# A change to a kernel

A Trainium2 kernel in raw Bass. Each change is traced through the code before it is run; then its result is given, and at the end why.

## The inputs

From the reference program:

~~~python
kernel_name = 'mk_early_fusion_embed_d1_tok_img256_r4_73974f'
~~~

The reference program's inputs, by name, type and shape:

~~~text
x: float32 [64, 64, 64, 3]
x_txt: int32 [64, 77]
L0_tok_fc0_w: float32 [3, 32]
L0_tok_fc0_b: float32 [32]
L0_tok_ln0_g: float32 [32]
L0_tok_ln0_b: float32 [32]
L0_tok_w1r: float32 [4, 32, 32, 12, 12]
L0_tok_w1i: float32 [4, 32, 32, 12, 12]
L0_tok_w2r: float32 [4, 32, 32, 12, 12]
L0_tok_w2i: float32 [4, 32, 32, 12, 12]
L0_tok_conv_w: float32 [4, 32, 32]
L0_tok_conv_b: float32 [4, 32]
L0_tok_ln_g: float32 [4, 32]
L0_tok_ln_b: float32 [4, 32]
L0_tok_fc1_w: float32 [32, 128]
L0_tok_fc1_b: float32 [128]
L0_tok_fc2_w: float32 [128, 64]
L0_tok_fc2_b: float32 [64]
L0_tok_fc3_w: float32 [64, 1]
L0_tok_fc3_b: float32 [1]
L0_txt_token_emb: float32 [8000, 64]
L0_txt_instr_emb: float32 [1024, 64]
L0_txt_arg_emb: float32 [1024, 64]
L0_txt_gamma: float32 [64]
L0_txt_beta: float32 [64]
L0_attn_W_qkv: float32 [192, 64]
L0_attn_W_proj: float32 [64, 64]
L0_attn_b_proj: float32 [64]
L0_attn_temperature: float32 [1]
L0_ffn_route_id: int32 [64]
L0_ffn_Wi: float32 [128, 64]
L0_ffn_bi: float32 [128]
L0_ffn_Wr: float32 [2, 16, 128, 128]
L0_ffn_br: float32 [2, 16, 128]
L0_ffn_Ws: float32 [2, 1, 128, 128]
L0_ffn_bs: float32 [2, 1, 128]
L0_ffn_Wo: float32 [64, 128]
L0_ffn_bo: float32 [64]
~~~

## The kernel

This version passes the check below. Parts that the changes do not touch are left out, as marked.

~~~python
import numpy as np
import concourse.bass as bass
from concourse import mybir
from contextlib import ExitStack, nullcontext
F32 = mybir.dt.float32
I32 = mybir.dt.int32
ALU = mybir.AluOpType
ACT = mybir.ActivationFunctionType
AX = mybir.AxisListType
IMGS, Y, X, C = 64, 64, 64, 32
PAIRS = IMGS // 2
KX, KYH = 12, 12
KY = 2 * KYH
MODES = KYH * KX
LAYERS = 4
CH = C // 2
STEM = 0
COUPLES = PAIRS // 2
TRIG = 2 * KX
EPS = 1e-5
TXT = 77
TOK = Y + TXT
TH = (TXT + 1) // 2
GATHERS = 8
WCH = MODES // COUPLES
ROWBUFS = 6
def at_least(eng, sem, value):
    if isinstance(value, int) and value <= 0:
        return
    eng.wait_ge(sem, value)
def waits_apart(eng, passed):
    eng.sem_inc(passed, 1)
def couple(step, i, per, pairs=2):
    for p in range(pairs):
        for j in range(per):
            step(i, p, j)
def each_step(eng, step, drain, per):
    couple(step, 0, per)
    couple(step, 1, per)
    with eng.Fori(2, COUPLES - 1) as i:
        couple(step, i, per)
    couple(step, COUPLES - 1, per)
    couple(step, COUPLES, per, drain)
def behind(i, p, j, lag, per):
    n, j = divmod(per * p + j - lag, per)
    i, p = i + n // 2, n % 2
    if isinstance(i, int) and not 0 <= i < COUPLES:
        return None
    return i, p, j
def token_network(nc, t, tokens):
    with ExitStack() as ctx:
        def sb(name, shape, dt=F32):
            return ctx.enter_context(nc.sbuf_tensor(name, shape, dt))
        def sem(name):
            return ctx.enter_context(nc.semaphore(name))
        h_dram = nc.dram_tensor("h_scratch", [PAIRS, 128, 16 * 128], F32).ap()
        g_dram = nc.dram_tensor("g_scratch", [KY, 2, IMGS, 2, 6 * CH * 2], F32).ap()
        wsb = sb("wsb", [128, MODES, 2, C])
        xsb = sb("xsb", [128, MODES, IMGS])
        hc = [sb(f"hc{p}", [128, 16, 128]) for p in range(2)]
        ho = [sb(f"ho{h}", [128, 8, 128]) for h in range(2)]
        hp = [sb(f"hp{p}", [128, 2, C, 2, 16]) for p in range(2)]
        zb = [sb(f"zb{p}", [128, 2, 512]) for p in range(2)]
        gin = sb("gin", [128, 4, 2, KX // 2, CH])
        gt = [sb(f"gt{p}", [128, CH, 4, 2, KX // 2]) for p in range(2)]
        asb = [sb(f"asb{p}", [128, 2 * KX, C, 2]) for p in range(2)]
        sq = [sb(f"sq{u}", [128, C + 1, 16]) for u in range(2)]
        sql = [sb(f"sql{u}", [128, 2, C + 1, 8]) for u in range(2)]
        zt = [sb(f"zt{h}", [128, 2, 512]) for h in range(2)]
        var = [sb(f"var{u}", [128, 16]) for u in range(2)]
        rstd = [sb(f"rstd{u}", [128, 16]) for u in range(2)]
        mhalf = sb("mhalf", [128, 16])
        sums, root, inv, step = ([sb(f"{n}{h}", [128, 2, 16]) for h in range(2)] for n in ("sums", "root", "inv", "step"))
        wmean = sb("wmean", [128, WCH, 2])
        gs = [flat[:, 768 * n:768 * n + 768].rearrange("p (g b s a c) -> p g b s a c", g=2, b=2, s=2, c=CH)
              for flat in (*(tile[:].rearrange("p u c v r -> p (u c v r)") for tile in hp), asb[1][:].rearrange("p x c s -> p (x c s)"))
              for n in range(2)]
        xin = [sb(f"xin{p}", [128, 2, 128]) for p in range(2)]
        a1 = sb("a1", [128, 4, 512])
        a2 = [sb(f"a2{k}", [128, 2, 512]) for k in range(2)]
        hst = [wsb[:, 16 * p:16 * p + 16].rearrange("p m s c -> p (m s c)") for p in range(2)]
        ident = sb("ident", [128, 128])
        d1 = sb("d1", [128, 2, 2 * KX, 2])
        cy = sb("cy", [128, KY])
        gbx = sb("gbx", [128, LAYERS, 2, C])
        dyi = sb("dyi", [128, 2, 32])
        ex = sb("ex", [128, 128])
        sgn = sb("sgn", [128, 1])
        side = sb("side", [128, 1])
        cw = sb("cw", [128, LAYERS, 2 * C])
        cwm = sb("cwm", [128, LAYERS, 2])
        cwl = sb("cwl", [128, 2 * C])
        cb = sb("cb", [64, LAYERS, C])
        cbm = sb("cbm", [64, LAYERS])
        f0 = sb("f0", [128, C, 16])
        f0m = sb("f0m", [128, 16])
        lnp = sb("lnp", [128, 2])
        stem_gb = sb("stem_gb", [128, 4])
        fc1 = sb("fc1", [128, 128])
        fc1b = sb("fc1b", [128, 1])
        fc2 = sb("fc2", [128, 64])
        fc2b = sb("fc2b", [128, 1])
        fc3 = sb("fc3", [128, 32])
        fc3b = sb("fc3b", [128, 1])
        state = sb("state", [128, TXT], I32)
        idx = sb("idx", [128, 3, TH], I32)
        emb = sb("emb", [128, TH, 64])
        txt_gb = sb("txt_gb", [128, 2, 64])
        tstat = sb("tstat", [128, TH])
        tmhalf = sb("tmhalf", [128, TH])
        PAD = 64
        add = [a1[:, b, 0:PAD + TXT] for b in range(2)]
        top = [a2[0][:, b, 0:PAD + TXT] for b in range(2)]
        pos, args = a1[:, 0, 256:256 + TXT], a2[0][:, 0, 256:256 + TXT]
        more = sb("more", [128, TH - 25, 64])
        by_row = lambda flat: flat.rearrange("p (a n) -> p a n", n=64)
        a2_rows = [by_row(tile[:].rearrange("p u n -> p (u n)")) for tile in a2]
        rows1 = [(slice(0, C), by_row(a1[:].rearrange("p y n -> p (y n)"))), (slice(C, TH), a2_rows[0][:, 0:TH - C])]
        rows2 = [(slice(0, 9), a2_rows[0][:, 7:16]), (slice(9, 25), a2_rows[1]), (slice(25, TH), more[:])]
        ps = ctx.enter_context(nc.psum_tensor("ps", [128, 8, 512], F32))
        def is_last(s):
            return isinstance(s, int) and s == LAYERS
        def main_ps(s, h, u):
            return ps[:, u if is_last(s) else 2 * h + u, :]
        t_mid, t_last = ps[:, 4, :], ps[:, 2, :]
        z_mid, z_last = [ps[:, 5 + c, :] for c in range(2)], [ps[:, 6 + c, 0:128] for c in range(2)]
        x_ps = ps[:, 6, 0:2 * MODES]
        a_ps = ps[:, 7, 0:8 * TRIG * 2]
        f1_ps, f2_ps, f3_ps = ps[:, 4:8, :], ps[:, 4:6, :], ps[:, 3, :]
        const_in = sem("const_in")
        late_in = sem("late_in")
        xin_ones = sem("xin_ones")
        small_step = sem("small_step")
        passed = sem("passed")
        zeroed = sem("zeroed")
        consts_ready = sem("consts_ready")
        xin_in = [sem(f"xin_in{p}") for p in range(2)]
        w_in = sem("w_in")
        w_mean = sem("w_mean")
        w_sub = sem("w_sub")
        w_cent = sem("w_cent")
        cw_ready = sem("cw_ready")
        main_ready = sem("main_ready")
        sq_ready = sem("sq_ready")
        var_ready = sem("var_ready")
        root_ready = sem("root_ready")
        newton = sem("newton")
        dc_ready = sem("dc_ready")
        rstd_ready = sem("rstd_ready")
        norm_ready = sem("norm_ready")
        gain_ready = sem("gain_ready")
        zt_ready = sem("zt_ready")
# ... lines 153 to 174 left out
        a2_ready = sem("a2_ready")
        f3_psr = sem("f3_psr")
# ... lines 177 to 188 left out
        late_loads = [(dyi, t["dyi"]), (ex, t["ex"]), (sgn, t["sgn"]), (side, t["side"]), (fc1, t["fc1_w"]), (fc1b, t["fc1_b"]),
                      (fc2, t["fc2_w"]), (fc2b, t["fc2_b"]), (fc3, t["fc3_w"]), (fc3b, t["fc3_b"])]
# ... lines 191 to 196 left out
        def where(i, p, h, lag):
            c = behind(i, p, h, lag, 2)
            return c and (2 * c[0] + c[1], c[2])
        def stored(eng, s, e):
            at_least(eng, g_out[e % ROWBUFS], 32 * (KY // 2 // ROWBUFS * (s - 1) + e // ROWBUFS))
# ... lines 202 to 227 left out
        def _(sp):
# ... lines 229 to 257 left out
            def stem_step(i, p, h):
                g = 2 * i + p
                if behind(i, p, h, 0, 2):
                    if p == 0 and h == 0:
                        load_w(0, i)
                    if h == 1 and (nxt := behind(i, p, 0, -4, 2)):
# ... lines 264 to 266 left out
                if c := where(i, p, h, 2):
# ... lines 268 to 286 left out
            def layer_pass(s):
                between(s, False)
                def step(i, p, h):
                    g = 2 * i + p
                    if p == 0 and h == 0 and behind(i, p, h, 0, 2):
                        load_w(s, i)
                    if nxt := where(i, p, h, -2):
# ... lines 294 to 296 left out
                    if h == 1 and behind(i, p, h, 0, 2) and (nxt := where(i, p, 0, -4)):
# ... lines 298 to 300 left out
                    if h == 0:
                        for lag in (3, 2):
                            if c := where(i, p, h, lag):
                                store_h(s, *c)
                each_step(sp, step, 2, 2)
            def last_pass(s):
                between(s, True)
                def step(i, p, h):
                    g = 2 * i + p
                    if behind(i, p, h, 0, 2) and (nxt := where(i, p, h, -4)):
# ... lines 311 to 317 left out
                    if h == 0 and (c := behind(i, p, 1, 4, 2)):
# ... lines 319 to 321 left out
                        for m in range(2):
                            for k in range(2):
                                for u in range(2):
                                    row = 32 * (2 * k + u)
                                    sp.dma_start(
                                        tokens[bass.ds(2 * n + m, 1)].rearrange("a y x -> (a y) x")[0:Y]
                                        .rearrange("(e k u v) x -> k u v e x", k=2, u=2, v=2)[k, u],
                                        hst[c[1]][row:row + 2].rearrange("v (e m x) -> v m e x", m=2, x=64)[:, m]
# ... lines 330 to 342 left out
        def _(pe):
            pe.wait_ge(const_in, NCONST)
            pe.wait_ge(consts_ready, CONSTS)
            def widen_stem(p, i, h):
                q = 2 * (2 * i + p) + h
                at_least(pe, norm_ready, 2 * q - 2)
# ... lines 349 to 403 left out
            def i1_last(b, g, h, e):
                if h == 0 and e == 0:
                    pe.wait_ge(gt_ready, rank(LAYERS, g) - PAIRS + 1)
                if isinstance(g, int):
                    at_least(pe, zl_ready, 8 * g + 4 * h + 2 * e)
# ... lines 409 to 412 left out
            def turn(s, b, g, h, k):
# ... lines 414 to 418 left out
                at_least(pe, hc_ready, n + k)
# ... lines 420 to 431 left out
            def f1(s, b, g, j):
# ... lines 433 to 436 left out
                at_least(pe, a_ready, 4 * rank(s, g) + j)
                for k in range(8):
                    for a in range(2):
                        for u in range(2):
                            row = 64 * a + 32 * u
                            last = nc.tensor.matmul(a_ps[row:row + 32, 2 * TRIG * k:2 * TRIG * k + 2 * TRIG],
                                                    hp[b][:, u, 8 * j + k].rearrange("p v r -> p (v r)"),
                                                    d1[:, a].rearrange("p x s -> p (x s)"),
                                                    start=True, stop=True, tile_position=(0, row))
                last.then_inc(a_psr, 1)
            def f2(s, b, g, m):
                if m == 0:
                    pe.wait_ge(a_ready, 4 * rank(s, g) + 4)
                    at_least(pe, x_ready, rank(s, g))
# ... lines 451 to 458 left out
            def stem():
                def step(i, p, h):
                    old, t = behind(i, p, h, 3, 2), behind(i, p, h, 2, 2)
                    if behind(i, p, h, 0, 2):
# ... lines 463 to 469 left out
                    if c := behind(i, p, h, 5, 2):
# ... lines 471 to 494 left out
                    if old:
                        turn(s, 0, g - 1, 0, 0)
                    if older:
                        with where_older(g):
                            f2(s, 0, g - 2, 1)
                    if old:
                        turn(s, 0, g - 1, 0, 1)
                    if here:
                        widen(s, 0, g, 1)
                        conv(s, 0, g, 1)
                    for j, piece in enumerate(((0, 6), (6, 11), (11, 16), None)):
                        if old:
                            f1(s, 0, g - 1, j)
                        if here and piece:
                            with where_next(g):
                                i1(s, g + 1, *piece)
                step(0)
                with pe.Fori(1, PAIRS) as g:
                    step(g)
                step(PAIRS)
                step(PAIRS + 1)
            def mix(s):
                before = KY // 2 * (s - 1)
                pe.wait_ge(x_ready, PAIRS * s)
                pe.wait_ge(w_cent, COUPLES * s)
                pe.wait_ge(hc_ready, 4 * PAIRS * s)
                waits_apart(pe, passed)
                for e in range(KY // 2):
                    if e >= 4:
                        for b in range(2):
                            pe.wait_ge(gs_ready[b], before + e - 3)
                        waits_apart(pe, passed)
                    for a in range(6):
                        for j in range(2):
                            for b in range(2):
                                k, mode = slice(64 * b, 64 * b + 64), KY * a + 2 * e + j
                                last = nc.tensor.matmul(
                                    ps[64 * j:64 * j + 64, 2 * (e % 4) + b, 64 * a:64 * a + 64],
                                    xsb[k, mode, :], wsb[k, mode].rearrange("k s c -> k (s c)"),
                                    start=True, stop=True, tile_position=(64 * b, 64 * j))
                    last.then_inc(mix_ready, 1)
                for b in range(2):
                    pe.wait_ge(gs_ready[b], KY // 2 * s)
                waits_apart(pe, passed)
            def fc1_rows(g, h, k):
                n = 4 * g + 2 * h + k
                pe.wait_ge(hc_ready, 4 * PAIRS * LAYERS + n + 1)
                at_least(pe, a2_ready, n)
                pe.wait_ge(zl_ready, batches_before(g, h, k))
                for y in range(4):
                    rows = slice(32 * y, 32 * y + 32)
                    last = nc.tensor.matmul(f1_ps[:, y, :], fc1[rows],
                                            ho[h][rows, 4 * k:4 * k + 4, :].rearrange("c a n -> c (a n)"),
                                            start=True, stop=True, tile_position=(32 * y, 0))
                last.then_inc(f1_psr, 1)
            def batches_before(g, h, k):
                n = 8 * g + 4 * h + 2 * k + 16
                return min(n, 8 * PAIRS) if isinstance(n, int) else n
            def fc2_rows(g, h, k):
                n = 4 * g + 2 * h + k
                for u in range(2):
                    pe.wait_ge(a1_ready, 2 * n + u + 1)
                    for v in range(2):
                        last = nc.tensor.matmul(f2_ps[64 * v:64 * v + 64, u, :], fc2[:], a1[:, 2 * u + v, :],
                                                start=True, stop=True, tile_position=(0, 64 * v))
                last.then_inc(f2_psr, 1)
            def fc3_rows(g, h):
                pe.wait_ge(a2_ready, 4 * g + 2 * h + 2)
                at_least(pe, hst_ready, 2 * g + h)
                for k in range(2):
                    for u in range(2):
                        row = 32 * (2 * k + u)
                        last = nc.tensor.matmul(f3_ps[row:row + 32], fc3[:], a2[k][:, u, :],
                                                start=True, stop=True, tile_position=(0, row))
                last.then_inc(f3_psr, 1)
            def loaded_last(b, g):
                return 8 * (g - b) + 16 + 16 * (LAYERS - 1) * PAIRS * (1 - b)
            def last_pass(s):
                def step(i, p, h):
                    g = 2 * i + p
                    heads, c, nxt = where(i, p, h, 2), where(i, p, h, 1), where(i, p, h, -2)
# ... lines 576 to 586 stand in the diff
                            i1_last(1 - p, *nxt, k)
                        if c:
                            turn_last(*c, k)
                each_step(pe, step, 2, 2)
            stem()
            pe.wait_ge(late_in, NLATE)
            pe.wait_ge(dc_ready, 1)
            mix(1)
            with pe.Fori(1, LAYERS) as s:
                i1(s, 0, 0, 16)
                layer(s)
                mix(s + 1)
            for h in range(2):
                for e in range(2):
                    i1_last(0, 0, h, e)
            pe.wait_ge(zl_ready, 8)
            last_pass(LAYERS)
        @block.scalar
        def _(act):
            act.wait_ge(const_in, NCONST)
            act.wait_ge(consts_ready, CONSTS)
            def square(s, g, h, u):
                q = 2 * rank(s, g) + h
                act.wait_ge(main_ready, q + 1)
                at_least(act, var_ready, 2 * q + u - 1)
                if is_last(s):
                    dst = sql[u][:, :, 0:C, :].rearrange("p v c r -> p v (c r)")
                else:
                    dst = sq[u][:, 0:C, :].rearrange("p (v c) n -> p v (c n)", v=2)
                nc.scalar.activation(dst, main_ps(s, h, u).rearrange("p (v n) -> p v n", v=2), ACT.Square
                                     ).then_inc(sq_ready, 1)
            def gelu(s, g, h, u):
                if u == 0 and h == 0:
                    act.wait_ge(a_psr, 4 * rank(s, g))
                if u == 0 and h == 1:
                    act.wait_ge(t_ready, 4 * rank(s, g))
                act.wait_ge(zt_ready, 4 * (rank(s, g) - PAIRS) + 2 * h + u + 1)
                nc.scalar.activation(hp_unit(0, h, u), zt[h][:, u].rearrange("p (n r) -> p n r", r=8), ACT.Gelu
                                     ).then_inc(hp_ready, 1)
            def hc_copy(s, g, h, k):
                if k == 0:
                    at_least(act, h_out[h], 16 * rank(s, g))
                act.wait_ge(t_ready, 4 * rank(s, g) + 2 * h + k + 1)
                dst = ho[h][:, 4 * k:4 * k + 4].rearrange("p a n -> p (a n)")
                if s is STEM:
                    nc.scalar.activation(dst, t_mid, ACT.Identity, bias=stem_gb[:, 1:2], scale=stem_gb[:, 0:1]).then_inc(hc_ready, 1)
                else:
                    nc.scalar.copy(dst, t_mid).then_inc(hc_ready, 1)
            def stem_root(g, h):
                act.wait_ge(var_ready, 4 * g + 2 * h + 2)
                nc.scalar.activation(root[h][:], sums[h][:], ACT.Sqrt).then_inc(root_ready, 1)
            def affine(g, h, k):
                act.wait_ge(t_ready, 4 * rank(LAYERS, g) + 2 * h + k + 1)
                nc.scalar.activation(ho[h][:, 4 * k:4 * k + 4].rearrange("p a n -> p (a n)"), t_last, ACT.Identity,
                                     bias=lnp[:, 1:2], scale=lnp[:, 0:1]).then_inc(hc_ready, 1)
            def a_copy(s, b, g, j):
                act.wait_ge(a_psr, 4 * rank(s, g) + j + 1)
                nc.scalar.copy(asb[b][:, :, 8 * j:8 * j + 8, :].rearrange("p x g s -> p g x s"),
                               a_ps.rearrange("p (g x s) -> p g x s", g=8, s=2)).then_inc(a_ready, 1)
            def z_copy(s, g):
                act.wait_ge(z_psr, rank(s, g) - PAIRS + 1)
                nc.scalar.copy(z_part(zb[0], CH, CH), z_mid[1][0:64 + 2 * TRIG].rearrange("k (c e n) -> k c e n", c=CH, e=2)
                               ).then_inc(zb_ready[1], 1)
            def x_copy(s, g):
                act.wait_ge(x_psr, rank(s, g) + 1)
                dst, src = xsb[:, :, bass.ds(2 * g, 2)], x_ps.rearrange("p (m k) -> p k m", m=2)
                if s is STEM:
                    nc.scalar.activation(dst, src, ACT.Copy, scale=stem_gb[:, 2:3]).then_inc(x_ready, 1)
                else:
                    nc.scalar.copy(dst, src).then_inc(x_ready, 1)
            def coefficients(s, g, n):
                if n == 0:
                    act.wait_ge(gt_in[0], 96 * (rank(s, g) - PAIRS + 1))
                dst, src = gt[0][:, :, :, n, :], gin[:, :, n].rearrange("k m a c -> k c m a")
                if n == 0:
                    nc.scalar.copy(dst, src)
                else:
                    nc.scalar.activation(dst, src, ACT.Copy, scale=side[:]).then_inc(gt_ready, 1)
            def stem():
                def step(i, p, h):
                    g, t, old = 2 * i + p, where(i, p, h, 2), behind(i, p, h, 3, 2)
                    if behind(i, p, h, 0, 2):
                        square(STEM, g, h, 0)
                        square(STEM, g, h, 1)
                    if old:
                        a_copy(STEM, old[1], 2 * old[0] + old[1], 2 * old[2])
                    if t:
                        hc_copy(STEM, *t, 0)
                    if behind(i, p, h, 0, 2):
                        stem_root(g, h)
                    if old:
                        a_copy(STEM, old[1], 2 * old[0] + old[1], 2 * old[2] + 1)
                    if (c := where(i, p, h, 5)) and c[1] == 1:
                        x_copy(STEM, c[0])
                    if t:
                        hc_copy(STEM, *t, 1)
                each_step(act, step, 3, 2)
            def layer(s):
                def even(i, p):
                    here, old, older, nxt = (where(i, p, 0, lag) for lag in (0, 2, 4, -2))
                    if older:
                        hc_copy(s, older[0], 1, 0)
                    if here:
                        square(s, here[0], 0, 0)
                    if older:
                        hc_copy(s, older[0], 1, 1)
                    if here:
                        square(s, here[0], 0, 1)
                    if old:
                        gelu(s, old[0], 1, 0)
                        hc_copy(s, old[0], 0, 0)
                    if here and nxt:
                        coefficients(s, nxt[0], 0)
                    if old:
                        gelu(s, old[0], 1, 1)
                        hc_copy(s, old[0], 0, 1)
                    if older:
                        x_copy(s, older[0])
                    if here and nxt:
                        coefficients(s, nxt[0], 1)
                def odd(i, p):
                    here, old, nxt = (where(i, p, 0, lag) for lag in (0, 2, -2))
                    if here:
                        square(s, here[0], 1, 0)
                        square(s, here[0], 1, 1)
                    if old:
                        for j in range(4):
                            if j == 3 and nxt:
                                z_copy(s, nxt[0])
                            a_copy(s, 0, old[0], j)
                    elif nxt:
                        z_copy(s, nxt[0])
                    if here:
                        gelu(s, here[0], 0, 0)
                        gelu(s, here[0], 0, 1)
                each_step(act, lambda i, p, h: odd(i, p) if h else even(i, p), 2, 2)
            def mix(s):
                for e in range(KY // 2):
                    stored(act, s, e)
                    act.wait_ge(mix_ready, KY // 2 * (s - 1) + e + 1)
                    nc.scalar.copy(gs[e % ROWBUFS][:, :, 1], by_group(ps[:, 2 * (e % 4) + 1, 0:KX * C])).then_inc(gs_ready[1], 1)
                    if e > 0:
                        store_rows(act, s, e - 1, 1)
                store_rows(act, s, KY // 2 - 1, 1)
                all_stored(act, s)
                load_rows(act, 0, 0, 1)
            def conv_weights(s):
                act.wait_ge(main_ready, 2 * PAIRS * s)
                nc.scalar.copy(cwl[:], cw[:, bass.ds(s - 1, 1)].rearrange("p a n -> p (a n)")).then_inc(cw_ready, 1)
            def gelu1(g, h, k):
                act.wait_ge(f1_psr, 4 * g + 2 * h + k + 1)
                for u in range(2):
                    nc.scalar.activation(a1[:, 2 * u:2 * u + 2, :], f1_ps[:, 2 * u:2 * u + 2, :], ACT.Gelu, bias=fc1b[:]
                                         ).then_inc(a1_ready, 1)
            def gelu2(g, h, k):
                act.wait_ge(f2_psr, 4 * g + 2 * h + k + 1)
                at_least(act, f3_psr, 2 * g + h)
                nc.scalar.activation(a2[k][:], f2_ps, ACT.Gelu, bias=fc2b[:]).then_inc(a2_ready, 1)
            def last_pass(s):
                def step(i, p, h):
                    heads, c = where(i, p, h, 2), where(i, p, h, 1)
# ... lines 748 to 754 stand in the diff
                            gelu2(*heads, k)
                        if c:
                            affine(*c, k)
                each_step(act, step, 2, 2)
            stem()
            act.sem_inc(hp_ready, 4 * PAIRS)
            act.wait_ge(late_in, NLATE)
            with act.Fori(1, LAYERS) as s:
                conv_weights(s)
                mix(s)
                for c in range(2):
                    coefficients(s, 0, c)
                z_copy(s, 0)
                layer(s)
            conv_weights(LAYERS)
            mix(LAYERS)
            for h in range(2):
                act.wait_ge(h_out[h], 16 * PAIRS * LAYERS)
            last_pass(LAYERS)
        @block.vector
        def _(dve):
            def text_rows():
                n = 0
                def link(*ins):
                    nonlocal n
                    for x in ins:
                        x.then_inc(scan, 1)
                    n += len(ins)
                    dve.wait_ge(scan, n)
                v = nc.vector
                link(*[v.memset(tile, 0.0) for tile in (*add, *top)], v.memset(idx[:], 0), v.memset(tmhalf[:], -0.5))
                dve.wait_ge(txt_in, 48)
                link(v.tensor_scalar(add[0][:, PAD + 1:], state[:, 0:TXT - 1], 5.0, None, ALU.is_equal))
                link(v.tensor_tensor(top[0][:, PAD:], add[0][:, PAD:], pos, ALU.mult))
                b = 0
                for d in (1, 2, 4, 8, 16, 32, 64):
                    link(v.tensor_tensor(add[1 - b][:, PAD:], add[b][:, PAD:], add[b][:, PAD - d:PAD - d + TXT], ALU.add),
                         v.tensor_tensor(top[1 - b][:, PAD:], top[b][:, PAD:], top[b][:, PAD - d:PAD - d + TXT], ALU.max))
                    b = 1 - b
                link(v.tensor_tensor(args, pos, top[b][:, PAD:], ALU.subtract))
                for half in range(2):
                    k, r, w = TH * half, slice(64 * half, 64 * half + 64), TH if half == 0 else TXT - TH
                    for m, src in enumerate((state[r, k:k + w], add[b][r, PAD + k:PAD + k + w], args[r, k:k + w])):
                        v.tensor_copy(idx[r, m, 0:w], src).then_inc(idx_ready, 1)
            def chained(n):
                def link(*ins):
                    nonlocal n
                    for x in ins:
                        x.then_inc(tnorm, 1)
                    n += len(ins)
                    dve.wait_ge(tnorm, n)
                return link
            def text_sum():
                v, wide, link = nc.vector, [128, TH, 64], chained(0)
                dve.wait_ge(gathered, 16 * 3 * TH)
                for rows in (rows1, rows2):
                    link(*[v.tensor_tensor(emb[:, piece], emb[:, piece], tile, ALU.add) for piece, tile in rows])
                link(v.tensor_reduce(tstat[:], emb[:], axis=AX.X, op=ALU.add))
                link(v.tensor_scalar(tstat[:], tstat[:], 1.0 / 64, None, ALU.mult))
                link(v.tensor_tensor(emb[:], emb[:], tstat[:].unsqueeze(2).to_broadcast(wide), ALU.subtract))
            def text_squares():
                v, link = nc.vector, chained(TNORM - 8)
                link(*[v.tensor_tensor(tile, emb[:, piece], emb[:, piece], ALU.mult) for piece, tile in rows1])
                link(*[v.tensor_reduce(tstat[:, piece], tile, axis=AX.X, op=ALU.add) for piece, tile in rows1])
                link(v.tensor_scalar(tstat[:], tstat[:], 1.0 / 64, EPS, ALU.mult, ALU.add))
            def text_end(n):
                v, wide = nc.vector, [128, TH, 64]
                if n == 0:
# ... lines 823 to 855 left out
            def reduce(s, g, h, u):
                n = 4 * rank(s, g) + 2 * h + u
                dve.wait_ge(sq_ready, n + 1)
                if s is STEM:
                    at_least(dve, root_ready, 2 * g + h - 1)
# ... lines 861 to 863 left out
                at_least(dve, rstd_ready, n - 1)
# ... lines 865 to 869 left out
            def normalise(s, g, h, u):
# ... lines 871 to 876 left out
                else:
                    at_least(dve, hp_ready, n - 3)
# ... lines 879 to 892 left out
            def stem_normalise(b, g, h, u):
                if u == 0:
                    dve.wait_ge(newton, 4 * (2 * g + h) + 4)
                    if h == 0:
                        at_least(dve, a_psr, 4 * (g - 1))
# ... lines 898 to 908 left out
            def bias(s, g, h, u):
# ... lines 910 to 917 left out
            def z_copy_last(b, g, h, e):
                dve.wait_ge(zl_psr, 4 * g + 2 * h + e + 1)
                for c in range(2):
                    nc.vector.tensor_copy(z_part_last(zb[b], CH * c + 8 * h + 4 * e, 4),
                                          z_last[c][0:64 + 2 * TRIG].rearrange("k (c n r) -> k c n r", c=4, r=8)
                                          ).then_inc(zl_ready, 1)
            def coefficients(b, g):
                dve.wait_ge(gt_in[b], 48 * (g - b) + 96 + 96 * (LAYERS - 1) * PAIRS * (1 - b))
                for n in range(2):
                    dst, src = gt[b][:, :, :, n, :], gin[:, :, n].rearrange("k m a c -> k c m a")
                    if n == 0:
                        nc.vector.tensor_copy(dst, src)
                    else:
                        nc.vector.tensor_scalar(dst, src, side[:], None, ALU.mult).then_inc(gt_ready, 1)
            def w_sum(s, i):
                dve.wait_ge(w_in, 16 * (COUPLES * s + i + 1))
                if not (isinstance(i, int) and i == 0 and s is STEM):
                    dve.wait_ge(w_cent, COUPLES * s + i)
                nc.vector.tensor_reduce(wmean[:], wsb[:, bass.ds(i * WCH, WCH)],
                                        axis=AX.X, op=ALU.add).then_inc(w_mean, 1)
            def stem():
                def step(i, p, h):
                    g, old = 2 * i + p, behind(i, p, h, 1, 2)
                    here = behind(i, p, h, 0, 2)
                    if old:
                        o = 2 * old[0] + old[1]
                        stem_scale(o, old[2])
                        for u in range(2):
                            stem_normalise(old[1], o, old[2], u)
                    if here:
                        for u in range(2):
                            reduce(STEM, g, h, u)
                    if p == 0 and h == 1 and here:
                        w_sum(STEM, i)
                for i in range(2):
                    couple(step, i, 2)
                text_rows()
                with dve.Fori(2, COUPLES) as i:
                    couple(step, i, 2)
                couple(step, COUPLES, 2, 3)
            def layer(s):
                def even(i, p):
                    here, old = where(i, p, 0, 0), where(i, p, 0, 1)
                    if old:
                        normalise(s, *old, 0)
                        gain(s, *old, 0)
                        bias(s, *old, 0)
                    if here:
                        reduce(s, *here, 0)
                    if old:
                        normalise(s, *old, 1)
                        gain(s, *old, 1)
                        bias(s, *old, 1)
                    if here:
                        reduce(s, *here, 1)
                def odd(i, p):
                    here, old = where(i, p, 1, 0), where(i, p, 1, 1)
                    if old:
                        normalise(s, *old, 0)
                        gain(s, *old, 0)
                        bias(s, *old, 0)
                    if here:
                        reduce(s, *here, 0)
                    if old:
                        normalise(s, *old, 1)
                    if here:
                        reduce(s, *here, 1)
                    if old:
                        gain(s, *old, 1)
                    if nxt := where(i, p, 0, -2):
                        z_copy(s, nxt[0])
                    if old:
                        bias(s, *old, 1)
                    if here and p == 0:
                        w_sum(s, i)
                each_step(dve, lambda i, p, h: odd(i, p) if h else even(i, p), 2, 2)
            def last_pass(s):
                def step(i, p, h):
# ... lines 996 to 1015 stand in the diff
                        text_end(2)
                each_step(dve, step, 2, 2)
            def out_copy(g, h, b):
                dve.wait_ge(f3_psr, 2 * g + h + 1)
                if h == 0:
                    at_least(dve, tok_out[b], 64 * (g - b))
                nc.vector.tensor_scalar(hst[b][:, 512 * h:512 * h + 512], f3_ps, fc3b[:], None, ALU.add).then_inc(hst_ready, 1)
            def mix(s):
                for e in range(KY // 2):
                    stored(dve, s, e)
                    dve.wait_ge(mix_ready, KY // 2 * (s - 1) + e + 1)
                    copy = nc.vector.tensor_copy(gs[e % ROWBUFS][:, :, 0], by_group(ps[:, 2 * (e % 4), 0:KX * C]))
                    if e == 0:
                        copy.then_inc(gs_part, 1)
                        dve.wait_ge(gs_part, s)
                        dc = gs[0][0:IMGS, :, 0, 0, 0, :]
                        copy = nc.vector.tensor_tensor(dc, dc, cb[:, bass.ds(s - 1, 1), :]
                                                       .rearrange("p a (g c) -> p (a g) c", g=2), ALU.add)
                    copy.then_inc(gs_ready[0], 1)
            stem()
            dve.wait_ge(x_ready, PAIRS)
            nc.vector.tensor_scalar(xsb[:, 0, :], xsb[:, 0, :], stem_gb[:, 3:4], None, ALU.add).then_inc(dc_ready, 1)
            dve.sem_inc(gain_ready, 4 * PAIRS)
            dve.wait_ge(late_in, NLATE)
            mix(1)
            text_sum()
            with dve.Fori(1, LAYERS) as s:
                z_copy(s, 0)
                layer(s)
                mix(s + 1)
            text_squares()
            coefficients(0, 0)
            for h in range(2):
                for e in range(2):
                    z_copy_last(0, 0, h, e)
            coefficients(1, 1)
            last_pass(LAYERS)
        @block.gpsimd
        def _(pool):
            nc.gpsimd.memset(gin[:], 0.0).then_inc(zeroed, 1)
            pool.wait_ge(const_in, NCONST)
            pool.wait_ge(consts_ready, CONSTS)
            def rstds(s, g, h, u):
                pool.wait_ge(var_ready, 4 * rank(s, g) + 2 * h + u + 1)
                nc.gpsimd.tensor_tensor(rstd[u][:], var[u][:], mhalf[:], ALU.pow).then_inc(rstd_ready, 1)
            def w_centre(s, i):
                k = COUPLES * s + i
                chunk = wsb[:, bass.ds(i * WCH, WCH)]
                if s is STEM and isinstance(i, int) and i == 0:
                    pool.wait_ge(late_in, NLATE)
                pool.wait_ge(w_mean, k + 1)
                waits_apart(pool, passed)
                nc.gpsimd.tensor_scalar(wmean[:], wmean[:], 1.0 / C, None, ALU.mult).then_inc(w_sub, 1)
                pool.wait_ge(w_sub, 2 * k + 1)
                nc.gpsimd.tensor_tensor(chunk, chunk, wmean[:].unsqueeze(3).to_broadcast([128, WCH, 2, C]),
                                        ALU.subtract).then_inc(w_sub, 1)
                pool.wait_ge(w_sub, 2 * k + 2)
                waits_apart(pool, passed)
                nc.gpsimd.tensor_tensor(chunk[:, :, 0, :], chunk[:, :, 0, :], sgn[:].unsqueeze(2).to_broadcast([128, WCH, C]),
                                        ALU.mult).then_inc(w_cent, 1)
            def run_pass(s, final=False):
                def step(i, p, h):
                    if behind(i, p, h, 0, 2):
                        for u in range(2):
                            rstds(s, 2 * i + p, h, u)
                        if p == 0 and h == 1 and not final:
                            w_centre(s, i)
                each_step(pool, step, 0, 2)
# ... lines 1084 to 1111 left out
def attention_and_experts(nc, t, tokens, out):
    with ExitStack() as ctx:
        def sb(name, shape, dt=F32):
            return ctx.enter_context(nc.sbuf_tensor(name, shape, dt))
# ... lines 1116 to 1164 left out
        ps = ctx.enter_context(nc.psum_tensor("pst", [128, 8, 512], F32))
# ... lines 1166 to 1222 left out
        def at(i, p, b, lag):
            return behind(i, p, b, lag, 3)
# ... lines 1225 to 1260 left out
        def _(pe):
# ... lines 1262 to 1264 left out
            def front1(i, p):
                g = num(i, p)
                pe.wait_ge(xn_ready, g + 1)
                at_least(pe, h1_ready, g - 2)
# ... lines 1269 to 1272 left out
            def front2(i, p):
                g = num(i, p)
                pe.wait_ge(xT_ready, g + 1)
                at_least(pe, v_ready, g)
# ... lines 1277 to 1286 left out
            def scores(i, p, b):
# ... lines 1288 to 1291 left out
                at_least(pe, sm_ready, k)
# ... lines 1293 to 1300 left out
            def turn(i, p, b):
                k = 3 * num(i, p) + b
                pe.wait_ge(exp_ready, k + 1)
                at_least(pe, pT_ready, k)
# ... lines 1305 to 1308 left out
            def values(i, p, b):
                k = 3 * num(i, p) + b
                pe.wait_ge(pT_ready, k + 1)
                if b == 0:
                    pe.wait_ge(v_ready, num(i, p) + 1)
                    at_least(pe, osb_ready, num(i, p))
# ... lines 1315 to 1334 left out
            def back_y(i, p):
                g = num(i, p)
                pe.wait_ge(yn_ready, g + 1)
                at_least(pe, fin_ready, g)
# ... lines 1339 to 1397 left out
        def _(act):
            act.wait_ge(t_zero, 4)
            act.wait_ge(t_const, 16 * len(loads))
            def xT_copy(i, p):
                g = num(i, p)
                act.wait_ge(xT_psr, g + 1)
                at_least(act, v_psr, g)
# ... lines 1405 to 1407 left out
            def qk_copy(i, p):
                g = num(i, p)
                act.wait_ge(k_psr, g + 1)
                at_least(act, km_ready, 2 * g)
# ... lines 1412 to 1423 left out
            def pT_copy(i, p, b):
                k = 3 * num(i, p) + b
                act.wait_ge(p_psr, k + 1)
                at_least(act, o_psr, k)
# ... lines 1428 to 1434 left out
            def relu_in(i, p):
                act.wait_ge(f_psr, 3 * num(i, p) + 1)
                nc.scalar.activation(ff[0][:].rearrange("k b m n -> k (b m n)"), ff_ps[:, 0:384], ACT.Relu, bias=bi[:]
                                     ).then_inc(f_ready, 1)
            def relu_layer(i, p, l):
                act.wait_ge(f_psr, 3 * num(i, p) + l + 2)
                for m in range(2):
                    last = nc.scalar.activation(ff[l + 1][:, :, m, :], ff_ps[:, 192 * m:192 * m + 192]
                                                .rearrange("k (b n) -> k b n", b=3), ACT.Relu, bias=wc[p][:, l, m, HID:HID + 1])
# ... lines 1444 to 1473 left out
        def _(dve):
# ... lines 1475 to 1502 left out
            def norm1(i, p):
                g = num(i, p)
                dve.wait_ge(xs_in[p], 32 * (i + 1))
                norm(xs[p], xn, xsq, st1, mu1, va1, c1, 1, va1_ready, g,
                     lambda: at_least(dve, xT_psr, g))
            def norm1_end(i, p):
                norm_end(xn, rs1, rs1_ready, xn_ready, num(i, p))
            def with_mask(i, p, b):
                k = 3 * num(i, p) + b
                dve.wait_ge(s_psr, k + 1)
                at_least(dve, p_psr, k - 1)
# ... lines 1514 to 1518 left out
            def row_max(i, p, b):
                k = 3 * num(i, p) + b
                dve.wait_ge(sm_ready, k + 1)
                at_least(dve, sub_ready, k - 1)
                n = (3 * p + b) % 2
                nc.vector.tensor_reduce(mx[n][:], sm[n][:], axis=AX.X, op=ALU.max).then_inc(mx_ready, 1)
            def o_norm(i, p):
# ... lines 1526 to 1530 left out
                at_least(dve, oT_psr, g)
# ... lines 1532 to 1534 left out
            def residual(i, p):
# ... lines 1536 to 1538 left out
                at_least(dve, h1b_ready, g - 1)
# ... lines 1540 to 1542 left out
                norm(h1[p], yn, ysq, st2, mu2, va2, c2, 0, va2_ready, g,
                     lambda: at_least(dve, yT_psr, g))
            def weights(i, p):
                g = num(i, p)
                at_least(dve, y_psr, g - 1)
# ... lines 1548 to 1552 left out
            def final(i, p):
# ... lines 1554 to 1556 left out
                at_least(dve, fin_out[p], 32 * i)
# ... lines 1558 to 1589 left out
        def _(pool):
# ... lines 1591 to 1598 left out
            def keys(i, p, m):
                g = num(i, p)
                if m == 0:
                    pool.wait_ge(k_ready, g + 1)
                    at_least(pool, s_psr, 3 * (g - 1))
# ... lines 1604 to 1611 left out
            def with_bias(i, p):
                g = num(i, p)
                pool.wait_ge(h1_ready, g + 1)
                at_least(pool, fin_ready, g - 1)
# ... lines 1616 to 1636 left out
def layouts(inp):
# ... lines 1638 to 1671 left out
    fc3 = np.zeros((2, 64, 32), np.float32)
    for y in range(2):
        fc3[y, :, y] = f("L0_tok_fc3_w")[:, 0]
    out["fc3_w"] = fc3.reshape(128, 32)
# ... lines 1676 to 1684 left out
    for b_ in range(3):
# ... lines 1686 to 1688 left out
        for m in range(2):
            mask[64 * m:64 * m + BLK, b_] = np.where(far, -1e30, 0)
    out["mask"] = mask
    head = np.where(np.arange(64)[:, None] // HD == np.arange(HEADS), HD ** -0.5, 0)
# ... lines 1693 to 1710 left out
    weight = np.where(kx == 0, 1.0, 2.0)[:, None] / (64 * 64)
# ... lines 1712 to 1739 left out
~~~

## The check

Each version is built for the chip and then run in the instruction-level simulator with its race detector on. The run must end, and the outputs must be finite and agree with the reference within bounds. A version can fail by a data race, a semaphore race, a deadlock, NaN or inf, wrong values, a read of memory that it has not written, or a refusal by the build. The simulator fills memory that was never written with NaN and refuses most reads of bytes that still belong to an earlier tile.

## Change 1, to the kernel above

~~~diff
--- before.py
+++ after.py
@@ -576,11 +576,11 @@
                     for k in range(2):
                         if heads:
                             fc1_rows(*heads, k)
-                        if k == 0 and (d := where(i, p, h, 3)):
-                            fc3_rows(*d)
-                        if k == 1 and behind(i, p, h, 0, 2):
+                        if k == 0 and behind(i, p, h, 0, 2):
                             widen(s, p, g, h)
                             conv(s, p, g, h)
+                        if k == 1 and (d := where(i, p, h, 3)):
+                            fc3_rows(*d)
                         if heads:
                             fc2_rows(*heads, k)
                         if nxt:
@@ -748,7 +748,7 @@
                     for k in range(2):
                         if heads:
                             gelu1(*heads, k)
-                        if k == 1 and behind(i, p, h, 0, 2):
+                        if k == 0 and behind(i, p, h, 0, 2):
                             square(s, 2 * i + p, h, 0)
                             square(s, 2 * i + p, h, 1)
                         if heads:
@@ -996,20 +996,19 @@
                     c, nxt = where(i, p, h, 1), where(i, p, h, -2)
                     if c:
                         normalise(s, *c, 0)
-                    if d := where(i, p, h, 3):
-                        out_copy(*d, 1 - p if h else p)
-                    if c:
                         normalise(s, *c, 1)
-                    if nxt:
-                        z_copy_last(1 - p, *nxt, 0)
-                    if h == 1 and (soon := where(i, p, 0, -4)):
-                        coefficients(p, soon[0])
                     if behind(i, p, h, 0, 2):
                         reduce(s, 2 * i + p, h, 0)
                     if nxt:
-                        z_copy_last(1 - p, *nxt, 1)
+                        z_copy_last(1 - p, *nxt, 0)
                     if behind(i, p, h, 0, 2):
                         reduce(s, 2 * i + p, h, 1)
+                    if h == 1 and (soon := where(i, p, 0, -4)):
+                        coefficients(p, soon[0])
+                    if d := where(i, p, h, 3):
+                        out_copy(*d, 1 - p if h else p)
+                    if nxt:
+                        z_copy_last(1 - p, *nxt, 1)
                     if isinstance(i, int) and i == 1 and p == 0:
                         text_end(h)
                     if isinstance(i, int) and i == 1 and p == 1 and h == 0:
~~~

### Trace

1. Hunks in order.
   - PE `last_pass`: `widen`/`conv` of the current unit (PSUM banks 0 and 1 via `main_ps`) move from k=1 to k=0. `fc3_rows(*d)` (bank 3, `f3_psr`, reads `a2[0]` and `a2[1]`) moves from k=0 to k=1, after `fc1_rows(*heads, 1)`.
   - ACT `last_pass`: the two `square` calls move from k=1 to k=0, between `gelu1(*heads, 0)` and `gelu2(*heads, 0)`.
   - DVE `last_pass`: the order becomes normalise 0 and 1, reduce 0, `z_copy_last` 0, reduce 1, `coefficients`, `out_copy`, `z_copy_last` 1.

2. Unit numbering. With per=2, let q = 2g+h be the unit of a step. `heads` is q-2, `c` is q-1, `nxt` is q+2 and `d` is q-3. At q=3 (i=0, p=1, h=1), `heads` is unit 1 (g=0, h=1) and `d` is unit 0, the first `d` that exists.

3. Conv moved to k=0: can the squares be starved? In step q, PE issues `fc1_rows(heads,0)` and then conv. ACT issues `gelu1(heads,0)` and then `square`, which waits `main_ready >= q+1`. Both queues have the same order here. `square` also waits `at_least(act, var_ready, 2 * q + u - 1)`, at most 2q for u=1; the reduces of units 0..q-1 give 2q. The internal waits of conv are left out. No cycle appears in the printed lines.

4. `zl_ready`: does `fc1_rows` still get its count? `batches_before` is 4(q-2)+2k+16 = 4q+8+2k. Each `z_copy_last` adds 2, and units 0..q+1 are copied before step q, giving 4q+8, which satisfies k=0. For k=1 the need is 4q+10, which requires `z_copy_last(nxt,0)` of this step. On DVE that now follows reduce 0, which needs `square` u=0, which needs the k=0 conv. PE issues that conv and `i1_last(nxt,0)` before `fc1_rows(heads,1)`. The early z copy is therefore reachable, provided the k=0 part of PE and ACT gets through.

5. `out_copy` moved late: it waits `dve.wait_ge(f3_psr, 2 * g + h + 1)` for `d`, which is q-2. DVE reaches it after `z_copy_last(nxt,0)`. `fc3_rows(d)` now sits behind `fc1_rows(heads,1)`, which needs that same z copy; the z copy comes first on DVE, so this pair alone does not cycle. `z_copy_last(nxt,1)` is not needed by `fc1_rows` until the next step.

6. `coefficients` moved: the next use of that `gt` is `i1_last` of pair g+2, one step later, with `gt_ready` waited at h=0, e=0. It still falls in the step before. Its loads on the SP queue are left out.

7. `fc3_rows` moved past `fc1_rows(heads,1)`: who needs its increment? `gelu2(heads,k)` has `at_least(act, f3_psr, 2 * g + h)`, with 2g+h = q-2, because it overwrites `a2[k]`, which fc3 reads. Units 0..q-4 have had fc3 before step q, giving q-3. So `gelu2(heads,0)` needs the `fc3_rows(d)` of this very step. Formerly that ran at k=0 on PE and was issued in time.

8. What precedes the new place on PE? `fc1_rows(heads,1)` has n = 4g+2h+1 and `at_least(pe, a2_ready, n)`. `a2_ready` rises once per `gelu2`, so this wait demands `gelu2(heads,0)`.

9. Run by numbers. At q=0 and q=1 there are no heads. At q=2, `heads` is unit 0: `gelu2` needs `f3_psr >= 0`, which is skipped, and `a2_ready` reaches 2. At q=3, `fc1_rows(0,1,0)` needs `a2_ready >= 2`, which is met. Conv runs, `fc2_rows(0,1,0)` runs after `gelu1`, then `i1_last` and `turn_last`. On ACT, `gelu2(0,1,0)` waits `f3_psr >= 1`, and its value is 0. On PE, k=1 begins with `fc1_rows(0,1,1)`, which waits `a2_ready >= 3`, and its value is 2. The next PE item would be `fc3_rows(0,0)`, the first increment of `f3_psr`. PE waits for ACT and ACT waits for PE.

10. Can anything else raise either semaphore? In the printed code only `fc3_rows` increments `f3_psr` and only `gelu2` increments `a2_ready`; the ACT preset `sem_inc` is on `hp_ready`. Each wait stands in its engine's own instruction stream, and the PE reordering that the Trainium skill states pulls only LDWEIGHTS ahead, never a later matmul past this. The cycle holds.

11. Ranking. No earlier race shows in steps 0 to 2: f1 uses banks 4 to 7, conv banks 0 and 1, t bank 2. The circular wait at unit 3 of the last pass holds on every schedule. The forecast is a deadlock between PE `fc1_rows` and ACT `gelu2`.

Verdict before the run: it deadlocks (chance of passing: 2 in 100).

### Result

The version deadlocked.

~~~text
DeadlockException: Deadlock detected!
simulate(): machine quiescent with 20 timeline(s) still parked — deadlock:
  core 0 I-10672: parked on SemWait { wait: SyncWait { sync_type: semaphore, id: 116, ant_name: Some("var_ready"), wait_mode: sem_ge_imm, wait_value: Some(521), wait_reg: None }, receive_overhead_ns: 35 }
  core 0 I-4756: parked on SemWait { wait: SyncWait { sync_type: semaphore, id: 158, ant_name: Some("a2_ready"), wait_mode: sem_ge_imm, wait_value: Some(3), wait_reg: None }, receive_overhead_ns: 12 }
  core 0 I-7888: parked on SemWait { wait: SyncWait { sync_type: semaphore, id: 159, ant_name: Some("f3_psr"), wait_mode: sem_ge_imm, wait_value: Some(1), wait_reg: None }, receive_overhead_ns: 8 }
[cut]
~~~

## Trying a fix

Steps 7 to 9 found it: I-4756, `a2_ready` 3, is PE's `fc1_rows(0,1,1)`; I-7888, `f3_psr` 1, is ACT's `gelu2(0,1,0)`. `var_ready` 521 is Pool's next unit, stranded behind; the rest is cut. One repair is to issue `fc3_rows` before the k=1 `fc1_rows`.

~~~diff
--- before.py
+++ after.py
@@ -580,5 +580,5 @@
                             widen(s, p, g, h)
                             conv(s, p, g, h)
-                        if k == 1 and (d := where(i, p, h, 3)):
+                        if k == 0 and (d := where(i, p, h, 3)):
                             fc3_rows(*d)
                         if heads:
~~~

`fc3_rows(d)` now follows conv at k=0. It needs only `a2_ready` and `hst_ready` counts from the step before, so `gelu2(heads,0)` gets `f3_psr` and frees `fc1_rows(heads,1)`. Conv, squares and DVE copies keep their new order, and bank 3 is still guarded by `hst_ready`. The remaining risk is a second fault in left-out waits of `widen`, `normalise` or the SP loads; the printed counts show none. Chance of passing: 85 in 100.

The patched version passed the check.

The run confirms that the order with `fc3_rows` at k=0 after conv passes the check; the patched version was not run on a chip. The patch cures the fault and gives up only the move of `fc3_rows` to k=1. The head of k=1, before `fc1_rows(*heads, 1)`, is another place, untested. "I-7888, `f3_psr` 1, is ACT's" is not settled: DVE's `out_copy(0,0,·)` waits for 1 too.

## Why change 1 failed

The deciding rule comes from the code: a wait holds everything behind it in its engine's stream, so an increment must not stand behind a wait that depends on it through another engine. In the passing kernel `fc3_rows(*d)` stood at k=0, ahead of that wait.

A chip would hang too (not run): the Trainium skill gives an unsatisfiable set of semaphore waits as a usual cause of a hang.

The trace in hindsight. The forecast was right. Steps 7 to 9 decided it, and the values found in step 9, `a2_ready >= 3` and `f3_psr >= 1`, are two that the message prints.

The count of step 7 holds on a recount: q-3 `fc3_rows` are finished before step q, and `gelu2(heads,0)` asks for q-2.

Steps 3 and 6 left the insides of `conv` and the SP loads open. The patched version keeps the new places of conv, the squares and `coefficients`, and its pass shows that these, taken together, neither deadlock nor race in the simulator.

To carry over. When an instruction that increments a semaphore is moved later in its engine's stream, list every semaphore it increments and check whether a wait it now stands behind depends, directly or through other engines, on that very increment; a wait that guards the reuse of a buffer, such as the one on `f3_psr` before `a2[k]` is overwritten, can close the cycle.
